# A change to a kernel

A Trainium2 kernel in raw Bass. Each change is traced through the code before it is run; then its result is given, and at the end why.

## The inputs

From the reference program:

~~~python
kernel_name = 'mk_early_fusion_d1_tok_img768_r4_377022'
~~~

The reference program's inputs, by name, type and shape:

~~~text
x: float32 [32, 3, 64, 64]
txt: float32 [32, 32, 192]
L0_tok_gamma: float32 [3840]
L0_tok_beta: float32 [3840]
L0_tok_W: float32 [3840, 192]
L0_tok_b: float32 [192]
L0_attn_w_qkv: float32 [192, 576]
L0_attn_w_proj: float32 [192, 192]
L0_attn_b_proj: float32 [192]
L0_attn_temperature: float32 [12, 1, 1]
L0_ffn_b2: float32 [192]
L0_ffn_W1: int32 [768, 192]
L0_ffn_b1: int32 [768]
L0_ffn_W2: int32 [192, 768]
L0_ffn_gelu_lut: int32 [64]
~~~

## The kernel

This version passes the check below. Parts that the changes do not touch are left out, as marked.

~~~python
from contextlib import ExitStack
import concourse.bass as bass
from concourse import mybir
ALU = mybir.AluOpType
ACT = mybir.ActivationFunctionType
AX = mybir.AxisListType
F32 = mybir.dt.float32
BF16 = mybir.dt.bfloat16
I32 = mybir.dt.int32
ds = bass.ds
P = 128
NB = 32
NTOK = 48
NPATCH = 4
E = 192
EC = 96
C2 = E // EC
T = NTOK // 4
TT = NPATCH
NROW = NB * NTOK
PIX = 16
WIN = PIX + 2
CH = 3
ROWS = CH * WIN
KC = 2 * ROWS
NCH = WIN // 2
NWIN = WIN * ROWS
CF = 6
PATCH_DIM = PIX * PIX * 15
SHIFTS = ((0, 0), (0, -1), (0, 1), (-1, 0), (1, 0))
NS = len(SHIFTS)
ORDER = (0, 1, 2, 3, 4)
HEADS = 12
D = 16
PAIRS = HEADS // 2
KPAD = 64
SCALE = D ** -0.5
NI = NB // 2
EPS = 1e-5
F = 768
FC = F // P
SIGN = (1, 3, 5)
LUT = 64
GT = 4
NG = T // GT
NORM_ACT = 3
NGT = GT * P
MAGIC = 1.5 * 2.0 ** 23
S_IN = 0.02
M1 = 0.02 * 0.01 / 0.05
S_OUT = 0.01 * 0.01
LUT_SHIFT = 118
ZP_G = 120.0
SLOT_OF = (0, 2, 1)
W1_BANKS, W2_BANKS = (2, 4, 5), (5, 6, 7)
Y_BANKS = (0, 1, 3, 7, 0, 1)
HID_BANKS = (4, 5, 6, 0, 1)
B_QK, B_S, B_V, B_X, B_PT, B_O = 0, 1, 3, 4, 5, 7
def later(i, n):
    return not isinstance(i, int) or i >= n
def exists(i):
    return not isinstance(i, int) or 0 <= i < NI
def placement(s, par):
    oy, ox = SHIFTS[s]
    first = 1 + ox
    dx = first + (par - first) % 2
    return dx - first, (dx - par) // 2, par * ROWS + 1 + oy
def build(nc, x, txt, gamma, beta, w_tok, b_tok, w_qkv, w_proj, b_proj, temp, b2, w1, b1, w2, lut, out):
    with ExitStack() as ctx:
        def sb(name, shape, dt=F32):
            return ctx.enter_context(nc.sbuf_tensor(name, shape, dt))
        def sem(name):
            return ctx.enter_context(nc.semaphore(name))
        ps = ctx.enter_context(nc.psum_tensor("ps", [P, 8, 512], F32))
        psb = ps.bitcast(BF16) if hasattr(ps, "bitcast") else ps[:, :, :].bitcast(BF16)
        ident = sb("ident", [P, P])
# ... lines 77 to 107 left out
        hn = sb("hn", [P, T, E])
# ... lines 109 to 111 left out
        hnt = sb("hnt", [EC, C2, NB * KPAD])
        wqkv = sb("wqkv", [EC, C2, 3 * E])
# ... lines 114 to 116 left out
        qs = sb("qs", [P, 2, 3, 2 * KPAD])
        vb = sb("vb", [P, 2, PAIRS, 2, 2, D])
        kc = wa_mem[:, 3000:3000 + 2 * 3 * NTOK].rearrange("p (b s k) -> p b s k", b=2, s=3)
# ... lines 120 to 190 left out
        brow_ready = sem("brow_ready")
        we_ready = sem("we_ready")
        tok_ps = sem("tok_ps")
        h_ready = sem("h_ready")
# ... lines 195 to 197 left out
        hnt_ready = sem("hnt_ready")
# ... lines 199 to 202 left out
        proj_ps, q_ready, kc_ready, k_ready, v_ready = (
            sem(n) for n in ("proj_ps", "q_ready", "kc_ready", "k_ready", "v_ready"))
        scores_ps, masked, max_ready, shifted, probs_ready = (
            sem(n) for n in ("scores_ps", "masked", "max_ready", "shifted", "probs_ready"))
# ... lines 207 to 212 left out
        y_ps, h2_ready, ln2v, ln2s, qb_ready, h2_bias = (
            sem(n) for n in ("y_ps", "h2_ready", "ln2v", "ln2s", "qb_ready", "h2_bias"))
# ... lines 215 to 221 left out
        def window(t):
            lo, hi = max(0, PIX * t - 1), min(64, PIX * t + PIX + 1)
            return xs_rows[:, :, lo:hi], lo - (PIX * t - 1), hi - lo
        def of_window(tile, d0, n):
            return tile.rearrange("p (x r) -> p r x", x=WIN)[:, :, d0:d0 + n]
        count_flat = count[:, :, :, :].rearrange("p x c y -> p (x c y)")
        hnt_tok = hnt[:, :, :].rearrange("p c (b n) -> p c b n", n=KPAD)[:, :, :, 0:NTOK].rearrange(
            "p c b (t q) -> p c t b q", q=4)
# ... lines 230 to 233 left out
        def squares(t):
            return ps[:, 4 + 2 * (t % 2):6 + 2 * (t % 2), :].rearrange("p b k -> p (b k)")[:, 0:NWIN]
        def xt_copy(eng, copy, t, done):
            for c0 in range(0, NCH, 3):
                j = 3 * t + c0 // 3
                eng.wait_ge(xt_ps, j + 1)
                copy(xt[:, t, c0:c0 + 3, :], ps[0:KC, j % 3, 0:3 * P].rearrange("p (c k) -> p c k", c=3)).then_inc(done, 1)
        def place_weights(eng, s):
            eng.wait_ge(wa_zero[s], 1)
            for par in range(2):
                px, ch, at = placement(s, par)
                for c in range(CH):
                    p0 = at + WIN * c
                    eng.dma_start(wa[p0:p0 + PIX, s, ch:ch + 8, :],
                                  w_rows[:, px:PIX:2, s * CH + c, :]).then_inc(w_in[s], 16)
        def hnt_copy(act, t, n):
            act.wait_ge(hnt_ps, n + 1)
            nc.scalar.copy(hnt_tok[:, :, t], ps[0:EC, n % 2, 0:2 * P].rearrange("p (c b q) -> p c b q", c=2, q=4)).then_inc(hnt_ready, 1)
        def layernorm_stats(tiles, then):
            for t in tiles:
                ins = nc.vector.bn_stats(stats[:, t, :], h[:, t])
            then(ins)
            for t in tiles:
                ins = nc.vector.bn_aggr(mv[:, t, :], stats[:, t, :])
            then(ins)
        def normalize(t):
            nc.vector.tensor_scalar(hn[:, t], h[:, t], mv[:, t, 0:1], rstd[:, t:t + 1],
                                    ALU.subtract, ALU.mult).then_inc(hn_ready, 1)
        def turn(pe, t, n):
            pe.wait_ge(hn_ready, (t - TT if t >= TT else T - TT + t) + 1)
            if n >= 2:
                pe.wait_ge(hnt_ready, n - 1)
            for c in range(C2):
                last = nc.tensor.transpose(ps[0:EC, n % 2, c * P:(c + 1) * P], hn[:, t, c * EC:(c + 1) * EC], ident[:, :])
            last.then_inc(hnt_ps, 1)
        block = ctx.enter_context(nc.Block())
        @block.sync
        def _(sp):
            sp.wait_ge(gb_zero, 1)
            sp.dma_start(gb[0:PIX, 0], gamma.rearrange("(y k) -> y k", y=PIX)).then_inc(gb_in, 16)
# ... lines 274 to 276 left out
                lo, hi = max(0, PIX * q - 1), min(64, PIX * q + PIX + 1)
                r0 = lo - (PIX * q - 1)
                sp.dma_start(xs_mem[q:P:NPATCH, :].rearrange("p (c r) -> p c r", c=CH)[:, :, r0 * 64:(r0 + hi - lo) * 64],
                             x[:, :, lo:hi, :].rearrange("b c r x -> b c (r x)")).then_inc(x_in, 16)
            for n, s in enumerate(ORDER):
                place_weights(sp, s)
                if n == 1:
                    sp.dma_start(h[:, TT:T, :], txt.rearrange("b (q t) e -> (b q) t e", t=T - TT)).then_inc(txt_in, 16)
            sp.dma_start(btok[:, :], b_tok.unsqueeze(0)).then_inc(btok_in, 16)
            for a, b, at in ((0, E, 0), (E + P, 2 * E, E), (E, E + P, 2 * P), (2 * E, 3 * E, 2 * E)):
                sp.dma_start(wqkv[:, :, at:at + b - a],
                             w_qkv.rearrange("(c p) n -> p c n", p=EC)[:, :, a:b]).then_inc(wqkv_in, 16)
            sp.dma_start(tempb[:, :], temp.rearrange("h a b -> (a b h)").partition_broadcast(P)).then_inc(temp_in, 16)
            sp.dma_start(bp[:, :], b_proj.partition_broadcast(P)).then_inc(bp_in, 16)
            sp.dma_start(wp[:, :, :], w_proj.rearrange("(c p) n -> p c n", p=EC)).then_inc(wp_in, 16)
            sp.dma_start(lutb[:, :], lut.partition_broadcast(P)).then_inc(lut_in, 16)
            sp.dma_start(b1i[:, :], b1.rearrange("(p i) -> p i", i=FC)).then_inc(b1_in, 16)
            sp.dma_start(w1i[:, :, :], w1.rearrange("(p i) e -> p i e", i=FC)).then_inc(w1_in, 16)
            sp.dma_start(b2b[:, :], b2.partition_broadcast(P)).then_inc(b2_in, 16)
            sp.dma_start(w2i[:, :, :], w2.rearrange("(c p) n -> p c n", p=EC)).then_inc(w2_in, 16)
            for gi in range(NG):
                if gi < NG - 1:
# ... lines 299 to 307 left out
        def _(pool):
            nstep = [0]
            def then(ins):
                nstep[0] += 1
                ins.then_inc(pool_step, 1)
                pool.wait_ge(pool_step, nstep[0])
# ... lines 314 to 347 left out
            for n in range(1, NS):
                pool.wait_ge(wg_ready, n + 1)
                gp.tensor_tensor(we[:, CF:], we[:, CF:], wg[:, n % 2], ALU.add).then_inc(we_pool, 1)
                pool.wait_ge(we_pool, n)
            pool.wait_ge(temp_in, 16)
            then(gp.tensor_tensor(dmask[:, :, :], eye[:, :].unsqueeze(1).broadcast_to([P, HEADS, NTOK]),
                                  tempb[:, :].unsqueeze(2).broadcast_to([P, HEADS, NTOK]), ALU.mult))
            gp.tensor_scalar(dmask[:, :, :], dmask[:, :, :], -1.0, 1.0, ALU.mult, ALU.add).then_inc(dmask_ready, 1)
            pool.wait_ge(bp_in, 16)
            pool.wait_ge(hn_ready, T - TT)
            def add_bias(lo, hi):
                gp.tensor_tensor(h[:, lo:hi], h[:, lo:hi], bp[:, :].unsqueeze(1).broadcast_to([P, hi - lo, E]),
                                 ALU.add).then_inc(h_bias, 1)
            add_bias(TT, T)
            def shift(i, buf):
                pool.wait_ge(max_ready, i + 1)
                gp.tensor_tensor(sm[:, buf], sm[:, buf],
                                 mx[:, buf].unsqueeze(2).broadcast_to([P, HEADS, NTOK]),
                                 ALU.subtract).then_inc(shifted, 1)
            def divide(i, buf):
                pool.wait_ge(rs_ready, i + 1)
                gp.tensor_tensor(pr[:, buf, :, 0:NTOK], pr[:, buf, :, 0:NTOK],
                                 rs[:, buf].unsqueeze(2).broadcast_to([P, HEADS, NTOK]),
                                 ALU.mult).then_inc(divided, 1)
            def own_keys(i, buf):
                pool.wait_ge(kc_ready, 4 * (i + 1))
                if later(i, 2):
                    pool.wait_ge(scores_ps, i - 1)
                gp.tensor_tensor(ks[:, buf], kc[:, buf].unsqueeze(2).broadcast_to([P, 3, 4, NTOK]),
                                 own_head[:, :].unsqueeze(1).unsqueeze(3).broadcast_to([P, 3, 4, NTOK]),
                                 ALU.mult).then_inc(k_ready, 1)
            def step(i, buf):
                if exists(i):
                    shift(i, buf)
                if exists(i - 1):
                    divide(i - 1, 1 - buf)
                if exists(i + 2):
                    own_keys(i + 2, buf)
# ... lines 386 to 396 left out
            def add_constant(gi):
                pool.wait_ge(qn_ready, NORM_ACT * (gi + 1))
                pool.wait_ge(qn_dve, (GT - NORM_ACT) * (gi + 1))
                r = slice(GT * gi, GT * gi + GT)
                gp.tensor_tensor(h[:, r], h[:, r], cb[:, :].unsqueeze(1).broadcast_to([P, GT, E]),
                                 ALU.add).then_inc(h2_bias, 1)
                pool.wait_ge(h2_bias, gi + 1)
            def add_residual(gi):
                for k in range(2):
                    pool.wait_ge(yo_scaled, 2 * gi + k + 1)
                    r = slice(GT * gi + 2 * k, GT * gi + 2 * k + 2)
                    gp.tensor_tensor(yo[:, r], yo[:, r], h[:, r], ALU.add).then_inc(y_ready, 1)
# ... lines 409 to 414 left out
        def _(act):
# ... lines 416 to 422 left out
            def square(t):
                act.wait_ge(centred, 2 * (t + 1))
                if t >= 2:
                    act.wait_ge(sq_summed, t - 1)
                a.square(squares(t), xc[:, t]).then_inc(sq_ready, 1)
            def centre(t):
                src, d0, n = window(t)
                act.wait_ge(mean_ready, t + 1)
                ins = a.activation(of_window(xc[:, t], d0, n), src, ACT.Identity, bias=mean_t[:, t:t + 1])
                if d0 > 0 or n < WIN:
                    col = 0 if d0 > 0 else WIN - 1
                    ins.then_inc(centred, 1)
                    a.activation(xc[:, t, col * ROWS:col * ROWS + ROWS], zcol[:, :], ACT.Identity,
                                 bias=mean_t[:, t:t + 1]).then_inc(centred, 1)
                else:
                    ins.then_inc(centred, 2)
# ... lines 439 to 448 left out
            def times_gamma(n, s):
                act.wait_ge(w_in[s], 16 * 6)
                if n >= 3:
                    act.wait_ge(we_pool, n - 2)
                for k in range(NCH - CF):
                    dst = we[:, CF + k] if n == 0 else wg[:, n % 2, k]
                    ins = a.activation(dst, wa[:, s, CF + k], ACT.Copy, scale=gbp[:, 0, s, CF + k:CF + k + 1])
                ins.then_inc(wg_ready, 1)
# ... lines 457 to 473 left out
            def w_copy(n, banks):
                act.wait_ge(wt_ps, n + 1)
                if n < FC:
                    a.copy(w1t[:, :, n, :], psb[0:EC, banks[n % 3], 0:2 * P].rearrange("p (c k) -> p c k", c=2)).then_inc(wt_ready, 1)
                else:
                    a.mul(w2t[:, n - FC, :], psb[:, banks[n % 3], 0:E], 0.5 if n - FC in SIGN else 1.0).then_inc(wt_ready, 1)
            for u in range(2):
                act.wait_ge(lnv_ready, 2 + u)
                a.sqrt(rstd[:, 2 * u:2 * u + 2], rstd[:, 2 * u:2 * u + 2]).then_inc(lns_ready, 1)
                if u == 0:
                    for t in range(TT + 4, T):
                        hnt_copy(act, t, t - TT)
                    act.wait_ge(w2_in, 16)
                    a.copy(w2b[:, :, :], w2i[:, :, :]).then_inc(w_cast, 1)
                    hnt_copy(act, 0, T - TT)
                    hnt_copy(act, 1, T - TT + 1)
                    for n in range(FC):
                        w_copy(n, W1_BANKS)
            act.wait_ge(lns_ready, 3)
            a.activation(warm[:, :], rstd[:, 0:1], ACT.Exp).then_inc(exp_table, 1)
            hnt_copy(act, 2, T - TT + 2)
            hnt_copy(act, 3, T - TT + 3)
            def q_copy(i, buf, bank=B_QK):
                act.wait_ge(kc_ready, 4 * (i + 1))
                if later(i, 2):
                    act.wait_ge(scores_ps, i - 1)
                for m in range(2):
                    at = slice(KPAD * m, KPAD * m + NTOK)
                    src = ps[:, bank, 0:2 * EC].rearrange("p (s k) -> p s k", s=2)[:, :, m * NTOK:(m + 1) * NTOK]
                    a.mul(qs[KPAD * m:KPAD * m + KPAD, buf, 0:2, at], src[0:KPAD], SCALE).then_inc(q_ready, 1)
                    a.mul(qs[KPAD * m:KPAD * m + KPAD, buf, 2, at], src[KPAD:P, 0], SCALE).then_inc(q_ready, 1)
            def v_copy(i, buf):
                act.wait_ge(pv_ps, i + 1)
                if later(i, 2):
                    act.wait_ge(o_ps, i - 1)
                for m in range(2):
                    for eo in range(2):
                        a.copy(vb[KPAD * eo:KPAD * eo + KPAD, buf, :, m, eo, 0:D],
                               ps[KPAD * m:KPAD * m + KPAD, B_V, 0:E].rearrange(
                                   "p (j e d) -> p j e d", e=2, d=D)[:, :, eo]).then_inc(v_ready, 1)
            def exp(i, buf):
                act.wait_ge(shifted, i + 1)
                if later(i, 2):
                    act.wait_ge(pt_ps, i - 1)
                a.activation(pr[:, buf, :, 0:NTOK], sm[:, buf], ACT.Exp).then_inc(probs_ready, 1)
            def stage(i, buf):
                if later(i, 2):
                    act.wait_ge(pv_ps, i - 1)
                a.copy(hp[:, buf], hnt[:, :, ds(i * 2 * KPAD, 2 * KPAD)]).then_inc(hp_ready, 1)
            def pt_copy(i, buf):
                act.wait_ge(pt_ps, i + 1)
                if later(i, 2):
                    act.wait_ge(o_ps, i - 1)
                a.copy(pt[:, buf], ps[:, B_PT:B_PT + 2, :].rearrange("p b k -> p (b k)")[:, 0:PAIRS * P].rearrange(
                    "p (j m k) -> p j m k", j=PAIRS, m=2)[:, :, :, 0:NTOK]).then_inc(pt_ready, 1)
            def aot_copy(i):
                act.wait_ge(o_ps, i + 1)
                o = ps[0:EC, B_O, 0:C2 * 2 * NTOK].rearrange("p (c m k) -> p c m k", c=2, m=2)
                for c in range(C2):
                    a.copy(aot_img[:, c, :, ds(2 * i, 2), :].rearrange("p t m q -> p m t q"),
                           o[:, c].rearrange("p m (t q) -> p m t q", q=4)).then_inc(aot_ready, 1)
            act.wait_ge(pads_zero, 5)
            q_copy(0, 0)
            q_copy(1, 1, B_X)
            stage(0, 0)
            for n in range(FC, 2 * FC):
                w_copy(n, W2_BANKS)
            act.wait_ge(wsum_bank, 1)
            a.copy(wsum[:, :], ps[:, B_O, 0:E]).then_inc(wsum_ps, 1)
            def step(i, buf):
                if exists(i - 3):
                    aot_copy(i - 3)
                if exists(i - 2):
                    pt_copy(i - 2, buf)
                if exists(i):
                    exp(i, buf)
                if exists(i + 2):
                    q_copy(i + 2, buf)
                if exists(i + 1):
                    stage(i + 1, 1 - buf)
                if exists(i):
                    v_copy(i, buf)
            for i in range(4):
                step(i, i % 2)
            with act.Fori(4, NI - 3, 2) as i:
                step(i, 0)
                step(i + 1, 1)
            step(NI - 2, 0)
            step(NI - 1, 1)
            a.sqrt(warm[:, :], rstd[:, 0:1]).then_inc(sqrt_table, 1)
            for i in range(NI, NI + 3):
                step(i, i % 2)
            n_steps = act.value_load(steps_i[0:1, 0:1], min_val=0, max_val=LUT)
            def ln2_std(gi):
                act.wait_ge(ln2v, gi + 1)
                a.sqrt(rstd[:, GT * gi:GT * gi + GT], rstd[:, GT * gi:GT * gi + GT]).then_inc(ln2s, 1)
            def ln2_norm(gi):
                act.wait_ge(rq_ready, 2 * (gi + 1))
                if gi >= 2:
                    act.wait_ge(qb_ready, gi - 1)
                for k in range(NORM_ACT):
                    t = GT * gi + k
                    a.activation(qn[:, gi % 2, k], h[:, t], ACT.Identity, bias=bq[:, t:t + 1],
                                 scale=rq[:, t:t + 1]).then_inc(qn_ready, 1)
            def qt_copy(gi):
                act.wait_ge(qt_ps, gi + 1)
                if gi >= 2:
                    act.wait_ge(f1_ps, FC * (gi - 1))
                a.copy(qt[:, gi % 2], psb[0:EC, 2, :].rearrange("p (c k) -> p c k", c=2)).then_inc(qt_ready, 1)
            def signs(gi, chunks=SIGN):
                for n in chunks:
                    job = FC * gi + n
                    act.wait_ge(f1_ps, job + 1)
                    if gi >= 2:
                        act.wait_ge(f2_ps, 2 * (gi - 1))
                    with act.If(n_steps < 2):
                        a.activation(g[:, gi % 2, n, :], ps[:, HID_BANKS[job % len(HID_BANKS)], :], ACT.Sign,
                                     bias=afast[:, n:n + 1]).then_inc(g_act, 1)
            def scale_out(gi):
                for k in range(2):
                    act.wait_ge(f2_ps, 2 * gi + k + 1)
                    r = slice(GT * gi + 2 * k, GT * gi + 2 * k + 2)
                    a.activation(yo[:, r], ps[:, 7 if k else 3, 0:2 * E].rearrange("p (t e) -> p t e", t=2), ACT.Copy,
                                 scale=sfin[:, 0:1]).then_inc(yo_scaled, 1)
# ... lines 598 to 613 left out
        def _(dve):
            v = nc.vector
            nstep = [0]
            def then(ins):
                nstep[0] += 1
                ins.then_inc(dve_step, 1)
                dve.wait_ge(dve_step, nstep[0])
# ... lines 621 to 643 left out
            def variance(t):
                dve.wait_ge(sq_ready, t + 1)
                v.scalar_tensor_tensor(squares(t), squares(t), 1.0, count_flat, ALU.mult, ALU.mult,
                                       accum_out=var_t[:, t:t + 1]).then_inc(sq_summed, 1)
            def fold(n, s):
                dve.wait_ge(w_in[s], 16 * 6)
                for ch in range(CF):
                    scale = gbp[:, 0, s, ch:ch + 1]
                    if n == 0:
                        ins = v.tensor_scalar(we[:, ch], wa[:, s, ch], scale, None, ALU.mult)
                    else:
                        ins = v.scalar_tensor_tensor(we[:, ch], wa[:, s, ch], scale, we[:, ch], ALU.mult, ALU.add)
                    if n == NS - 1:
                        ins.then_inc(we_ready, 1)
                    elif ch == CF - 1:
                        then(ins)
# ... lines 660 to 681 left out
            def steps_of_table():
                dve.wait_ge(lut_in, 16)
                dve.wait_ge(b1_in, 16)
                dve.wait_ge(pads_zero, 5)
                v.tensor_copy(b1f[:, :], b1i[:, :])
                v.tensor_copy(kf[:, :], kidx[:, :])
                then(v.tensor_copy(lf[:, :], lutb[:, :]))
                v.memset(df[:, 0:1], 0.0)
                v.tensor_tensor(df[:, 1:LUT], lf[:, 1:LUT], lf[:, 0:LUT - 1], ALU.subtract)
                v.tensor_tensor(lcol[:, 2:3], lf[:, LUT - 1:LUT], lf[:, 0:1], ALU.subtract)
                then(v.tensor_scalar(th0[:, :], kf[:, :], 250.0, -250.0 * LUT_SHIFT - 125.0, ALU.mult, ALU.add))
                then(v.tensor_scalar(thr[:, :], th0[:, :], M1, MAGIC, ALU.mult, ALU.add))
                then(v.tensor_scalar(thr[:, :], thr[:, :], MAGIC - LUT_SHIFT, None, ALU.subtract))
                then(v.tensor_tensor(thr[:, :], thr[:, :], kf[:, :], ALU.is_lt))
                then(v.tensor_tensor(thr[:, :], thr[:, :], th0[:, :], ALU.add))
                then(v.tensor_scalar(nz[:, :], df[:, :], 0.0, None, ALU.not_equal))
                then(v.tensor_reduce(lcol[:, 0:1], nz[:, :], AX.X, ALU.add))
                then(v.tensor_tensor(nz[:, :], nz[:, :], thr[:, :], ALU.mult))
                then(v.tensor_reduce(lcol[:, 1:2], nz[:, :], AX.X, ALU.add))
                then(v.tensor_copy(steps_i[:, :], lcol[:, 0:1]))
                then(v.tensor_scalar(tfast[:, :], b1f[:, :], -1.0, lcol[:, 1:2], ALU.mult, ALU.add))
                v.tensor_scalar(afast[:, :], tfast[:, :], -1.0, 0.5, ALU.mult, ALU.add)
                v.tensor_tensor(tall[:, :, :], thr[:, :].unsqueeze(1).broadcast_to([P, FC, LUT]),
                                b1f[:, :].unsqueeze(2).broadcast_to([P, FC, LUT]), ALU.subtract)
                then(v.tensor_scalar(lcol[:, 3:4], lcol[:, 0:1], 1.5, None, ALU.is_gt))
                v.tensor_scalar(lcol[:, 4:5], lcol[:, 2:3], -1.0, 1.0, ALU.mult, ALU.add)
                then(v.tensor_scalar(lcol[:, 5:6], lcol[:, 3:4], -0.5, 0.5, ALU.mult, ALU.add))
                v.tensor_tensor(lcol[:, 6:7], lcol[:, 4:5], lcol[:, 3:4], ALU.mult)
                then(v.tensor_tensor(lcol[:, 7:8], lcol[:, 5:6], lcol[:, 2:3], ALU.mult))
                v.tensor_scalar(sfin[:, :], lcol[:, 6:7], lcol[:, 2:3], S_OUT, ALU.add, ALU.mult)
                then(v.tensor_scalar(cbf[:, :], lcol[:, 7:8], lf[:, 0:1], ZP_G, ALU.add, ALU.add))
                then(v.tensor_scalar(cbf[:, :], cbf[:, :], S_OUT, None, ALU.mult))
            dve.wait_ge(brow_ready, 1)
            for u in range(2):
                r = slice(2 * u, 2 * u + 2)
                for t in range(2 * u, 2 * u + 2):
                    dve.wait_ge(tok_ps, t + 1)
                    v.scalar_tensor_tensor(h[:, t], ps[:, 4 + t, 0:E], rstd_t[:, t:t + 1], brow[:, :],
                                           ALU.mult, ALU.add).then_inc(h_ready, 1)
                dve.wait_ge(h_ready, 2 * u + 2)
                layernorm_stats(range(2 * u, 2 * u + 2), then)
                v.tensor_scalar(rstd[:, r], mv[:, r, 1], EPS, None, ALU.add).then_inc(lnv_ready, 1)
                dve.wait_ge(lns_ready, 2 + u)
                then(v.reciprocal(rstd[:, r], rstd[:, r]))
                for t in range(2 * u, 2 * u + 2):
                    normalize(t)
                if u == 0:
                    steps_of_table()
            dve.wait_ge(dmask_ready, 1)
            def k_copy(i, buf, bank=B_QK):
                dve.wait_ge(proj_ps, i + 1)
                if later(i, 2):
                    dve.wait_ge(k_ready, i - 1)
                for m in range(2):
                    src = ps[:, bank, EC:3 * EC].rearrange("p (s k) -> p s k", s=2)[:, :, m * NTOK:(m + 1) * NTOK]
                    v.tensor_copy(kc[KPAD * m:KPAD * m + KPAD, buf, 1:3], src[KPAD:P]).then_inc(kc_ready, 1)
                    v.tensor_copy(kc[KPAD * m:KPAD * m + KPAD, buf, 0], src[0:KPAD, 1]).then_inc(kc_ready, 1)
            def mask(i, buf):
                dve.wait_ge(scores_ps, i + 1)
                if later(i, 2):
                    dve.wait_ge(probs_ready, i - 1)
                v.tensor_tensor(sm[:, buf].rearrange("p (s n) k -> p s (n k)", s=3),
                                ps[:, B_S:B_S + 2, :].rearrange("p b (s k) -> p (b s) k", s=2)[:, 0:3, 0:4 * NTOK],
                                dmask[:, :, :].rearrange("p (s n) k -> p s (n k)", s=3), ALU.mult).then_inc(masked, 1)
            def row_max(i, buf):
                dve.wait_ge(masked, i + 1)
                v.tensor_reduce(mx[:, buf], sm[:, buf], AX.X, ALU.max).then_inc(max_ready, 1)
            def row_sum(i, buf):
                dve.wait_ge(probs_ready, i + 1)
                if later(i, 2):
                    dve.wait_ge(divided, i - 1)
                v.tensor_reduce(rs[:, buf], pr[:, buf, :, 0:NTOK], AX.X, ALU.add).then_inc(summed, 1)
                dve.wait_ge(summed, i + 1)
                v.reciprocal(rs[:, buf], rs[:, buf]).then_inc(rs_ready, 1)
            dve.wait_ge(ready, 2)
            k_copy(0, 0)
            k_copy(1, 1, B_X)
            mask(0, 0)
            row_max(0, 0)
            def step(i, buf):
                if exists(i + 2):
                    k_copy(i + 2, buf)
                if exists(i + 1):
                    mask(i + 1, 1 - buf)
                    row_max(i + 1, 1 - buf)
                row_sum(i, buf)
            for i in range(4):
                step(i, i % 2)
# ... lines 770 to 778 left out
            dve.wait_ge(h_bias, 2)
            def residual(u):
                r = slice(2 * u, 2 * u + 2)
                dve.wait_ge(y_ps, u + 1)
                v.tensor_tensor(h[:, r], h[:, r], ps[:, Y_BANKS[u], 0:2 * E].rearrange("p (t e) -> p t e", t=2),
                                ALU.add).then_inc(h2_ready, 1)
                dve.wait_ge(h2_ready, u + 1)
                for t in range(2 * u, 2 * u + 2):
                    v.bn_stats(stats[:, t, :], h[:, t]).then_inc(stats_ready, 1)
            def variances(gi):
                r = slice(GT * gi, GT * gi + GT)
                dve.wait_ge(stats_ready, GT * (gi + 1))
                for t in range(GT * gi, GT * gi + GT):
                    ins = v.bn_aggr(mv[:, t, :], stats[:, t, :])
                then(ins)
                v.tensor_scalar(rstd[:, r], mv[:, r, 1], EPS, None, ALU.add).then_inc(ln2v, 1)
            def factors(gi):
                r = slice(GT * gi, GT * gi + GT)
                dve.wait_ge(ln2s, gi + 1)
                then(v.reciprocal(rq[:, r], rstd[:, r]))
                then(v.tensor_scalar(rq[:, r], rq[:, r], 1.0 / S_IN, None, ALU.mult))
                v.scalar_tensor_tensor(bq[:, r], mv[:, r, 0], -1.0, rq[:, r], ALU.mult, ALU.mult).then_inc(rq_ready, 2)
                dve.wait_ge(rq_ready, 2 * (gi + 1))
            def normalize_last(gi):
                for k in range(NORM_ACT, GT):
                    t = GT * gi + k
                    v.tensor_scalar(qn[:, gi % 2, k], h[:, t], rq[:, t:t + 1], bq[:, t:t + 1],
                                    ALU.mult, ALU.add).then_inc(qn_dve, 1)
            def quantize(gi):
                dve.wait_ge(qn_dve, (GT - NORM_ACT) * (gi + 1))
                dve.wait_ge(qn_ready, NORM_ACT * (gi + 1))
                then(v.tensor_scalar(qr[:, gi % 2], qn[:, gi % 2], -128.0, 127.0, ALU.max, ALU.min))
                if gi >= 2:
                    dve.wait_ge(qt_ps, gi - 1)
                v.tensor_scalar(qb[:, gi % 2], qr[:, gi % 2], MAGIC, MAGIC, ALU.add, ALU.subtract).then_inc(qb_ready, 1)
# ... lines 814 to 843 left out
            def finish(gi):
                dve.wait_ge(h2_bias, gi + 1)
                for k in range(2):
                    r = slice(GT * gi + 2 * k, GT * gi + 2 * k + 2)
                    dve.wait_ge(f2_ps, 2 * gi + k + 1)
                    v.scalar_tensor_tensor(yo[:, r], ps[:, 7 if k else 3, 0:2 * E].rearrange("p (t e) -> p t e", t=2),
                                           sfin[:, 0:1], h[:, r], ALU.mult, ALU.add).then_inc(y_last, 1)
# ... lines 851 to 853 left out
            factors(0)
            normalize_last(0)
            residual(2)
            quantize(0)
            residual(3)
            variances(1)
            factors(1)
            normalize_last(1)
            residual(4)
            residual(5)
            variances(2)
            quantize(1)
            factors(2)
            normalize_last(2)
            steps_of(0)
# ... lines 869 to 873 left out
        def _(pe):
            mm = nc.tensor.matmul
            tr = nc.tensor.transpose
            def keep_clock(n, bank):
                for _ in range(n):
                    mm(ps[:, bank, 0:P], ones[:, :], ones[:, :], start=True, stop=True)
# ... lines 880 to 894 left out
            def turn_windows(t):
                pe.wait_ge(centred, 2 * (t + 1))
                for c0 in range(0, NCH, 3):
                    j = 3 * t + c0 // 3
                    if 3 <= j < 6:
                        pe.wait_ge(xt_dve, j - 2)
                    elif j >= 6:
                        pe.wait_ge(xt_act, j - 5)
                    for k in range(3):
                        last = tr(ps[0:KC, j % 3, k * P:(k + 1) * P], xc[:, t, (c0 + k) * KC:(c0 + k + 1) * KC], ident[:, :])
                    last.then_inc(xt_ps, 1)
            def bias_row(n, s):
                pe.wait_ge(w_in[s], 16 * 6)
                for ch in range(NCH):
                    j = (n * NCH + ch) % 4
                    last = mm(ps[32 * j:32 * j + 32, 3, 0:E], gbp[:, 1, s, ch:ch + 1].broadcast_to([KC, 32]), wa[:, s, ch],
                              start=(n == 0 and ch < 4), stop=(n == NS - 1 and ch >= NCH - 4),
                              tile_position=(0, 32 * j), skip_group_check=True)
                if n == NS - 1:
                    last.then_inc(bpart_ps, 1)
# ... lines 915 to 923 left out
            for t in range(TT):
# ... lines 925 to 934 left out
                if t == 0:
                    pe.wait_ge(bpart_ready, 1)
                    pe.wait_ge(btok_in, 16)
                    mm(ps[:, 3, 0:E], ones[:, :], bpart[:, :], start=True, stop=False)
                    mm(ps[:, 3, 0:E], ones[0:1, :], btok[:, :], start=False, stop=True).then_inc(brow_ps, 1)
                if t == 2:
                    turn(pe, 0, T - TT)
                    turn(pe, 1, T - TT + 1)
            def turn_weights(n, banks):
                if n % FC >= 3:
                    pe.wait_ge(wt_ready, n - 2)
                bank = banks[n % 3]
                for c in range(C2):
                    if n < FC:
                        last = tr(psb[0:EC, bank, c * P:(c + 1) * P], w1b[:, n, c * EC:(c + 1) * EC], identb[:, :])
                    else:
                        last = tr(psb[:, bank, c * EC:(c + 1) * EC], w2b[:, c, n - FC:F:FC], identb[0:EC, 0:EC])
                last.then_inc(wt_ps, 1)
            pe.wait_ge(w_cast, 1)
            pe.wait_ge(ready, 2)
            pe.wait_ge(h_ready, 2)
            for n in range(FC):
                turn_weights(n, W1_BANKS)
                keep_clock(1, 3)
            keep_clock(6, 3)
            for t in range(2, TT):
                turn(pe, t, T - TT + t)
            keep_clock(4, 2)
            pe.wait_ge(wqkv_in, 16 * 4)
            pe.wait_ge(hnt_ready, T)
            pe.wait_ge(pads_zero, 5)
            def project(i, buf, bank=B_QK):
                if later(i, 2):
                    pe.wait_ge(q_ready, 4 * i)
                for m in range(3):
                    for c in range(C2):
                        last = mm(ps[:, bank, m * EC:(m + 1) * EC], wqkv[:, c, m * P:(m + 1) * P],
                                  hnt[:, c, ds(i * 2 * KPAD, 2 * KPAD)].rearrange("p (m k) -> p m k", m=2)[:, :, 0:NTOK], start=(c == 0), stop=(c == 1))
                last.then_inc(proj_ps, 1)
            def project_values(i, buf):
                pe.wait_ge(hp_ready, i + 1)
                if later(i, 1):
                    pe.wait_ge(v_ready, 4 * i)
                for c in range(C2):
                    last = mm(ps[:, B_V, 0:E], hp[:, buf, c], wqkv[:, c, 2 * E:3 * E], start=(c == 0), stop=(c == 1))
                last.then_inc(pv_ps, 1)
            def scores(i, buf):
                pe.wait_ge(q_ready, 4 * (i + 1))
                pe.wait_ge(k_ready, i + 1)
                if later(i, 1):
                    pe.wait_ge(masked, i)
                for n, slot in enumerate(SLOT_OF):
                    last = mm(ps[:, B_S + n // 2, (n % 2) * 256:(n % 2) * 256 + 4 * NTOK], qs[:, buf, slot],
                              ks[:, buf, slot].rearrange("p n k -> p (n k)"), start=True, stop=True)
                last.then_inc(scores_ps, 1)
            def turn_probs(i, buf):
                pe.wait_ge(divided, i + 1)
                if later(i, 1):
                    pe.wait_ge(pt_ready, i)
                for j in range(PAIRS):
                    last = tr(ps[:, B_PT + j // 4, (j % 4) * P:(j % 4) * P + P],
                              pr[:, buf, 2 * j:2 * j + 2, :].rearrange("p e k -> p (e k)"), ident[:, :])
                last.then_inc(pt_ps, 1)
            def values(i, buf):
                pe.wait_ge(pt_ready, i + 1)
                pe.wait_ge(v_ready, 4 * (i + 1))
                if later(i, 1):
                    pe.wait_ge(aot_ready, 2 * i)
                for c in range(C2):
                    for m in range(2):
                        for k in range(3):
                            j = 3 * c + k
                            last = mm(ps[32 * k:32 * k + 32, B_O, (2 * c + m) * NTOK:(2 * c + m + 1) * NTOK],
                                      vb[:, buf, j, m].rearrange("p e d -> p (e d)"), pt[:, buf, j, m],
                                      start=True, stop=True, tile_position=(0, 32 * k))
                last.then_inc(o_ps, 1)
            project(0, 0)
            project(1, 1, B_X)
            scores(0, 0)
            pe.wait_ge(w_cast, 2)
            for n in range(FC, 2 * FC):
                turn_weights(n, W2_BANKS)
            pe.wait_ge(wt_ready, 2 * FC)
            for n in range(FC):
                last = mm(ps[:, B_O, 0:E], onesb[:, 1 if n in SIGN else 0], w2t[:, n], start=(n == 0), stop=(n == FC - 1))
            last.then_inc(wsum_bank, 1)
            def step(i, buf):
                if exists(i + 2):
                    project(i + 2, buf)
                if exists(i + 1):
                    scores(i + 1, 1 - buf)
                if exists(i):
                    project_values(i, buf)
                if exists(i - 2):
                    values(i - 2, buf)
                if exists(i - 1):
                    turn_probs(i - 1, 1 - buf)
            for i in range(4):
                if i == 2:
                    pe.wait_ge(wsum_ps, 1)
                step(i, i % 2)
            with pe.Fori(4, NI - 3, 2) as i:
                step(i, 0)
                step(i + 1, 1)
            for i in range(NI - 2, NI + 2):
                step(i, i % 2)
            keep_clock(3, B_QK)
            pe.wait_ge(aot_ready, 2 * NI)
            pe.wait_ge(wp_in, 16)
            for u in range(T // 2):
                if u >= 4:
                    pe.wait_ge(h2_ready, u - 3)
                for t in range(2):
                    tile = 2 * u + t
                    for c in range(C2):
                        last = mm(ps[:, Y_BANKS[u], t * E:(t + 1) * E], aot[:, c, tile * P:(tile + 1) * P], wp[:, c],
                                  start=(c == 0), stop=(c == 1))
                last.then_inc(y_ps, 1)
            def turn_q(gi):
                pe.wait_ge(qb_ready, gi + 1)
                if gi >= 1:
                    pe.wait_ge(qt_ready, gi)
                for c in range(C2):
                    for k in range(GT):
                        last = tr(psb[0:EC, 2, (GT * c + k) * P:(GT * c + k + 1) * P],
                                  qb[:, gi % 2, k, c * EC:(c + 1) * EC], identb[:, :])
                last.then_inc(qt_ps, 1)
            def wait_steps(gi, n):
                mine = [k for k in range(FC) if (k in SIGN) == (n in SIGN)]
                pe.wait_ge(g_act if n in SIGN else g_dve, len(mine) * gi + mine.index(n) + 1)
            def ffn_in(gi, chunks=range(FC)):
                pe.wait_ge(qt_ready, gi + 1)
                for n in chunks:
                    job = FC * gi + n
                    if job >= len(HID_BANKS):
                        wait_steps(*divmod(job - len(HID_BANKS), FC))
                    elif HID_BANKS[job] in Y_BANKS:
                        pe.wait_ge(h2_ready, T // 2)
                    for c in range(C2):
                        last = mm(ps[:, HID_BANKS[job % len(HID_BANKS)], :], w1t[:, c, n], qt[:, gi % 2, c, :],
                                  start=(c == 0), stop=(c == 1))
                    last.then_inc(f1_ps, 1)
            def ffn_out(gi):
                pe.wait_ge(h2_ready, 4)
                pe.wait_ge(g_dve, (FC - len(SIGN)) * (gi + 1))
                pe.wait_ge(g_act, len(SIGN) * (gi + 1))
                for k in range(2):
                    if gi >= 1:
                        pe.wait_ge(yo_scaled, 2 * (gi - 1) + k + 1)
                    for t in range(2):
                        for n in range(FC):
                            last = mm(ps[:, 7 if k else 3, t * E:(t + 1) * E], g[:, gi % 2, n, (2 * k + t) * P:(2 * k + t + 1) * P],
                                      w2t[:, n], start=(n == 0), stop=(n == FC - 1))
                    last.then_inc(f2_ps, 1)
            turn_q(0)
            pe.wait_ge(h2_ready, 3)
            keep_clock(6, 3)
            ffn_in(0, range(FC - 1))
            keep_clock(5, 3)
            turn_q(1)
            keep_clock(4, 3)
            ffn_in(0, (FC - 1,))
            ffn_in(1)
# ... lines 1098 to 1102 left out
_INS = ["x", "txt", "L0_tok_gamma", "L0_tok_beta", "L0_tok_W", "L0_tok_b", "L0_attn_w_qkv", "L0_attn_w_proj",
        "L0_attn_b_proj", "L0_attn_temperature", "L0_ffn_b2", "L0_ffn_W1", "L0_ffn_b1", "L0_ffn_W2",
        "L0_ffn_gelu_lut"]
def kernel(**inputs):
# ... lines 1107 to 1112 left out
    for name in _INS:
        a = _np.ascontiguousarray(inputs[name])
        arrays[f"in_{name}"] = a
        args.append(nc.dram_tensor(f"in_{name}", a.shape, _mybir.dt.from_np(a.dtype), kind="ExternalInput").ap())
    args.append(nc.dram_tensor("out_h", (NB, NTOK, E), F32, kind="ExternalOutput").ap())
# ... lines 1118 to 1121 left out
~~~

## The check

Each version is built for the chip and then run in the instruction-level simulator with its race detector on. The run must end, and the outputs must be finite and agree with the reference within bounds. A version can fail by a data race, a semaphore race, a deadlock, NaN or inf, wrong values, a read of memory that it has not written, or a refusal by the build. The simulator fills memory that was never written with NaN and refuses most reads of bytes that still belong to an earlier tile.

## Change 1, to the kernel above

~~~diff
--- before.py
+++ after.py
@@ -52,10 +52,10 @@
 LUT_SHIFT = 118
 ZP_G = 120.0
 SLOT_OF = (0, 2, 1)
-W1_BANKS, W2_BANKS = (2, 4, 5), (5, 6, 7)
+W1_BANKS, W2_BANKS = (4, 5, 6), (5, 6, 7)
 Y_BANKS = (0, 1, 3, 7, 0, 1)
 HID_BANKS = (4, 5, 6, 0, 1)
-B_QK, B_S, B_V, B_X, B_PT, B_O = 0, 1, 3, 4, 5, 7
+B_QK, B_QK2, B_S, B_V, B_PT, B_O = 0, 1, 2, 4, 5, 7
 def later(i, n):
     return not isinstance(i, int) or i >= n
 def exists(i):
@@ -248,7 +248,7 @@
                                   w_rows[:, px:PIX:2, s * CH + c, :]).then_inc(w_in[s], 16)
         def hnt_copy(act, t, n):
             act.wait_ge(hnt_ps, n + 1)
-            nc.scalar.copy(hnt_tok[:, :, t], ps[0:EC, n % 2, 0:2 * P].rearrange("p (c b q) -> p c b q", c=2, q=4)).then_inc(hnt_ready, 1)
+            nc.scalar.copy(hnt_tok[:, :, t], ps[0:EC, n % 3, 0:2 * P].rearrange("p (c b q) -> p c b q", c=2, q=4)).then_inc(hnt_ready, 1)
         def layernorm_stats(tiles, then):
             for t in tiles:
                 ins = nc.vector.bn_stats(stats[:, t, :], h[:, t])
@@ -261,10 +261,10 @@
                                     ALU.subtract, ALU.mult).then_inc(hn_ready, 1)
         def turn(pe, t, n):
             pe.wait_ge(hn_ready, (t - TT if t >= TT else T - TT + t) + 1)
-            if n >= 2:
-                pe.wait_ge(hnt_ready, n - 1)
+            if n >= 3:
+                pe.wait_ge(hnt_ready, n - 2)
             for c in range(C2):
-                last = nc.tensor.transpose(ps[0:EC, n % 2, c * P:(c + 1) * P], hn[:, t, c * EC:(c + 1) * EC], ident[:, :])
+                last = nc.tensor.transpose(ps[0:EC, n % 3, c * P:(c + 1) * P], hn[:, t, c * EC:(c + 1) * EC], ident[:, :])
             last.then_inc(hnt_ps, 1)
         block = ctx.enter_context(nc.Block())
         @block.sync
@@ -280,7 +280,7 @@
                              x[:, :, lo:hi, :].rearrange("b c r x -> b c (r x)")).then_inc(x_in, 16)
             for n, s in enumerate(ORDER):
                 place_weights(sp, s)
-                if n == 1:
+                if n == 3:
                     sp.dma_start(h[:, TT:T, :], txt.rearrange("b (q t) e -> (b q) t e", t=T - TT)).then_inc(txt_in, 16)
             sp.dma_start(btok[:, :], b_tok.unsqueeze(0)).then_inc(btok_in, 16)
             for a, b, at in ((0, E, 0), (E + P, 2 * E, E), (E, E + P, 2 * P), (2 * E, 3 * E, 2 * E)):
@@ -370,7 +370,7 @@
                                  rs[:, buf].unsqueeze(2).broadcast_to([P, HEADS, NTOK]),
                                  ALU.mult).then_inc(divided, 1)
             def own_keys(i, buf):
-                pool.wait_ge(kc_ready, 4 * (i + 1))
+                pool.wait_ge(kc_ready, 2 * (i + 2 - buf))
                 if later(i, 2):
                     pool.wait_ge(scores_ps, i - 1)
                 gp.tensor_tensor(ks[:, buf], kc[:, buf].unsqueeze(2).broadcast_to([P, 3, 4, NTOK]),
@@ -493,15 +493,15 @@
             a.activation(warm[:, :], rstd[:, 0:1], ACT.Exp).then_inc(exp_table, 1)
             hnt_copy(act, 2, T - TT + 2)
             hnt_copy(act, 3, T - TT + 3)
-            def q_copy(i, buf, bank=B_QK):
-                act.wait_ge(kc_ready, 4 * (i + 1))
+            def q_copy(i):
+                act.wait_ge(kc_ready, 2 * (i + 2))
                 if later(i, 2):
-                    act.wait_ge(scores_ps, i - 1)
+                    act.wait_ge(scores_ps, i)
+                q = ps[:, B_QK, 0:4 * EC].rearrange("p (s b m k) -> p b s m k", s=2, b=2, m=2)
                 for m in range(2):
-                    at = slice(KPAD * m, KPAD * m + NTOK)
-                    src = ps[:, bank, 0:2 * EC].rearrange("p (s k) -> p s k", s=2)[:, :, m * NTOK:(m + 1) * NTOK]
-                    a.mul(qs[KPAD * m:KPAD * m + KPAD, buf, 0:2, at], src[0:KPAD], SCALE).then_inc(q_ready, 1)
-                    a.mul(qs[KPAD * m:KPAD * m + KPAD, buf, 2, at], src[KPAD:P, 0], SCALE).then_inc(q_ready, 1)
+                    rows, at = slice(KPAD * m, KPAD * m + KPAD), slice(KPAD * m, KPAD * m + NTOK)
+                    a.mul(qs[rows, :, 0:2, at], q[0:KPAD, :, :, m], SCALE).then_inc(q_ready, 1)
+                    a.mul(qs[rows, :, 2, at], q[KPAD:P, :, 0, m], SCALE).then_inc(q_ready, 1)
             def v_copy(i, buf):
                 act.wait_ge(pv_ps, i + 1)
                 if later(i, 2):
@@ -533,8 +533,7 @@
                     a.copy(aot_img[:, c, :, ds(2 * i, 2), :].rearrange("p t m q -> p m t q"),
                            o[:, c].rearrange("p m (t q) -> p m t q", q=4)).then_inc(aot_ready, 1)
             act.wait_ge(pads_zero, 5)
-            q_copy(0, 0)
-            q_copy(1, 1, B_X)
+            q_copy(0)
             stage(0, 0)
             for n in range(FC, 2 * FC):
                 w_copy(n, W2_BANKS)
@@ -547,8 +546,8 @@
                     pt_copy(i - 2, buf)
                 if exists(i):
                     exp(i, buf)
-                if exists(i + 2):
-                    q_copy(i + 2, buf)
+                if exists(i + 2) and buf == 0:
+                    q_copy(i + 2)
                 if exists(i + 1):
                     stage(i + 1, 1 - buf)
                 if exists(i):
@@ -560,9 +559,10 @@
                 step(i + 1, 1)
             step(NI - 2, 0)
             step(NI - 1, 1)
+            step(NI, 0)
+            step(NI + 1, 1)
             a.sqrt(warm[:, :], rstd[:, 0:1]).then_inc(sqrt_table, 1)
-            for i in range(NI, NI + 3):
-                step(i, i % 2)
+            step(NI + 2, 0)
             n_steps = act.value_load(steps_i[0:1, 0:1], min_val=0, max_val=LUT)
             def ln2_std(gi):
                 act.wait_ge(ln2v, gi + 1)
@@ -728,14 +728,15 @@
                 if u == 0:
                     steps_of_table()
             dve.wait_ge(dmask_ready, 1)
-            def k_copy(i, buf, bank=B_QK):
-                dve.wait_ge(proj_ps, i + 1)
+            def k_copy(i):
+                dve.wait_ge(proj_ps, i + 2)
                 if later(i, 2):
-                    dve.wait_ge(k_ready, i - 1)
+                    dve.wait_ge(k_ready, i)
+                k = ps[:, B_QK:B_QK2 + 1, 2 * EC:4 * EC].rearrange("p s (b m k) -> p b s m k", b=2, m=2)
                 for m in range(2):
-                    src = ps[:, bank, EC:3 * EC].rearrange("p (s k) -> p s k", s=2)[:, :, m * NTOK:(m + 1) * NTOK]
-                    v.tensor_copy(kc[KPAD * m:KPAD * m + KPAD, buf, 1:3], src[KPAD:P]).then_inc(kc_ready, 1)
-                    v.tensor_copy(kc[KPAD * m:KPAD * m + KPAD, buf, 0], src[0:KPAD, 1]).then_inc(kc_ready, 1)
+                    rows = slice(KPAD * m, KPAD * m + KPAD)
+                    v.tensor_copy(kc[rows, :, 1:3], k[KPAD:P, :, :, m]).then_inc(kc_ready, 1)
+                    v.tensor_copy(kc[rows, :, 0], k[0:KPAD, :, 1, m]).then_inc(kc_ready, 1)
             def mask(i, buf):
                 dve.wait_ge(scores_ps, i + 1)
                 if later(i, 2):
@@ -754,13 +755,12 @@
                 dve.wait_ge(summed, i + 1)
                 v.reciprocal(rs[:, buf], rs[:, buf]).then_inc(rs_ready, 1)
             dve.wait_ge(ready, 2)
-            k_copy(0, 0)
-            k_copy(1, 1, B_X)
+            k_copy(0)
             mask(0, 0)
             row_max(0, 0)
             def step(i, buf):
-                if exists(i + 2):
-                    k_copy(i + 2, buf)
+                if exists(i + 2) and buf == 0:
+                    k_copy(i + 2)
                 if exists(i + 1):
                     mask(i + 1, 1 - buf)
                     row_max(i + 1, 1 - buf)
@@ -857,9 +857,9 @@
             quantize(0)
             residual(3)
             variances(1)
+            residual(4)
             factors(1)
             normalize_last(1)
-            residual(4)
             residual(5)
             variances(2)
             quantize(1)
@@ -952,25 +952,27 @@
                 last.then_inc(wt_ps, 1)
             pe.wait_ge(w_cast, 1)
             pe.wait_ge(ready, 2)
-            pe.wait_ge(h_ready, 2)
+            pe.wait_ge(h_ready, 3)
+            pe.wait_ge(brow_ready, 1)
             for n in range(FC):
                 turn_weights(n, W1_BANKS)
                 keep_clock(1, 3)
             keep_clock(6, 3)
             for t in range(2, TT):
                 turn(pe, t, T - TT + t)
-            keep_clock(4, 2)
+            keep_clock(4, 3)
             pe.wait_ge(wqkv_in, 16 * 4)
             pe.wait_ge(hnt_ready, T)
             pe.wait_ge(pads_zero, 5)
-            def project(i, buf, bank=B_QK):
+            def project(i):
                 if later(i, 2):
-                    pe.wait_ge(q_ready, 4 * i)
-                for m in range(3):
+                    pe.wait_ge(q_ready, 2 * i)
+                for m, (bank, at) in enumerate(((B_QK, 0), (B_QK, 2 * EC), (B_QK2, 2 * EC))):
                     for c in range(C2):
-                        last = mm(ps[:, bank, m * EC:(m + 1) * EC], wqkv[:, c, m * P:(m + 1) * P],
-                                  hnt[:, c, ds(i * 2 * KPAD, 2 * KPAD)].rearrange("p (m k) -> p m k", m=2)[:, :, 0:NTOK], start=(c == 0), stop=(c == 1))
-                last.then_inc(proj_ps, 1)
+                        last = mm(ps[:, bank, at:at + 2 * EC], wqkv[:, c, m * P:(m + 1) * P],
+                                  hnt[:, c, ds(i * 2 * KPAD, 4 * KPAD)].rearrange("p (m k) -> p m k", m=4)[:, :, 0:NTOK],
+                                  start=(c == 0), stop=(c == 1))
+                last.then_inc(proj_ps, 2)
             def project_values(i, buf):
                 pe.wait_ge(hp_ready, i + 1)
                 if later(i, 1):
@@ -979,7 +981,7 @@
                     last = mm(ps[:, B_V, 0:E], hp[:, buf, c], wqkv[:, c, 2 * E:3 * E], start=(c == 0), stop=(c == 1))
                 last.then_inc(pv_ps, 1)
             def scores(i, buf):
-                pe.wait_ge(q_ready, 4 * (i + 1))
+                pe.wait_ge(q_ready, 2 * (i + 2 - buf))
                 pe.wait_ge(k_ready, i + 1)
                 if later(i, 1):
                     pe.wait_ge(masked, i)
@@ -1008,8 +1010,7 @@
                                       vb[:, buf, j, m].rearrange("p e d -> p (e d)"), pt[:, buf, j, m],
                                       start=True, stop=True, tile_position=(0, 32 * k))
                 last.then_inc(o_ps, 1)
-            project(0, 0)
-            project(1, 1, B_X)
+            project(0)
             scores(0, 0)
             pe.wait_ge(w_cast, 2)
             for n in range(FC, 2 * FC):
@@ -1019,12 +1020,14 @@
                 last = mm(ps[:, B_O, 0:E], onesb[:, 1 if n in SIGN else 0], w2t[:, n], start=(n == 0), stop=(n == FC - 1))
             last.then_inc(wsum_bank, 1)
             def step(i, buf):
-                if exists(i + 2):
-                    project(i + 2, buf)
+                if exists(i + 2) and buf == 0:
+                    project(i + 2)
                 if exists(i + 1):
                     scores(i + 1, 1 - buf)
                 if exists(i):
                     project_values(i, buf)
+                if isinstance(i, int) and i >= NI:
+                    keep_clock(2, B_QK)
                 if exists(i - 2):
                     values(i - 2, buf)
                 if exists(i - 1):
@@ -1038,12 +1041,12 @@
                 step(i + 1, 1)
             for i in range(NI - 2, NI + 2):
                 step(i, i % 2)
-            keep_clock(3, B_QK)
+            keep_clock(4, B_QK)
             pe.wait_ge(aot_ready, 2 * NI)
             pe.wait_ge(wp_in, 16)
-            for u in range(T // 2):
-                if u >= 4:
-                    pe.wait_ge(h2_ready, u - 3)
+            def out_proj(u):
+                if Y_BANKS[u] in Y_BANKS[:u]:
+                    pe.wait_ge(h2_ready, Y_BANKS.index(Y_BANKS[u]) + 1)
                 for t in range(2):
                     tile = 2 * u + t
                     for c in range(C2):
@@ -1069,7 +1072,7 @@
                     if job >= len(HID_BANKS):
                         wait_steps(*divmod(job - len(HID_BANKS), FC))
                     elif HID_BANKS[job] in Y_BANKS:
-                        pe.wait_ge(h2_ready, T // 2)
+                        pe.wait_ge(h2_ready, T // 2 - Y_BANKS[::-1].index(HID_BANKS[job]))
                     for c in range(C2):
                         last = mm(ps[:, HID_BANKS[job % len(HID_BANKS)], :], w1t[:, c, n], qt[:, gi % 2, c, :],
                                   start=(c == 0), stop=(c == 1))
@@ -1086,9 +1089,10 @@
                             last = mm(ps[:, 7 if k else 3, t * E:(t + 1) * E], g[:, gi % 2, n, (2 * k + t) * P:(2 * k + t + 1) * P],
                                       w2t[:, n], start=(n == 0), stop=(n == FC - 1))
                     last.then_inc(f2_ps, 1)
+            for u in range(T // 2 - 1):
+                out_proj(u)
             turn_q(0)
-            pe.wait_ge(h2_ready, 3)
-            keep_clock(6, 3)
+            out_proj(T // 2 - 1)
             ffn_in(0, range(FC - 1))
             keep_clock(5, 3)
             turn_q(1)
~~~

### Trace

1. The diff, in order.
   - Constants: `W1_BANKS` (2,4,5) to (4,5,6). `B_X` goes, `B_QK2`=1 arrives, `B_S` 1 to 2 (banks 2-3), `B_V` 3 to 4.
   - `hnt_copy`/`turn`: bank `n % 2` to `n % 3`; wait `hnt_ready` n-1 to n-2, from n=3.
   - SP: the `txt` DMA moves from n==1 to n==3.
   - `own_keys`: new `kc_ready` count.
   - ACT: `q_copy(i)` serves a pair and is called at buf 0; steps NI and NI+1 move ahead of the warm `sqrt`.
   - DVE: `k_copy(i)` serves a pair; `residual(4)` moves ahead of `factors(1)`.
   - PE: `h_ready` 3 and `brow_ready` before W1; `keep_clock(4, 3)`; paired `project`; `scores` count; extra `keep_clock` on bank 0; `out_proj` split around `turn_q(0)`; the `h2_ready` 3 wait goes; `ffn_in` bank waits loosen.

2. Layout of the paired projection. `hnt[:, c, ds(i*128, 256)]` viewed as m=4, k=64 and cut to 48 gives 192 columns. The last pair is i=14: 1792+256=2048=NB*KPAD, in bounds. The m=0 group goes to bank 0 columns 0:192, m=1 to bank 0 columns 192:384, m=2 to bank 1 columns 192:384. Each output stays inside one bank. The second start in bank 0 clears has_written bits, as the Trainium skill's PSUM page says, but m=0 has already finished both its matmuls, so no sum is lost.

3. Do the copies pick the same numbers as before? Old q slots 0:2 were rows 0:64 of m=0,1 and slot 2 was rows 64:128 of m=0. New `q` splits 384 as s(2) b(2) m(2) k(48): s=0 is m=0, s=1 is m=1, b is the buffer. `q[0:KPAD, :, :, m]` is [64,2,2,48] and the target `qs[rows, :, 0:2, at]` is [64,2,2,48]. For keys, s=0 is bank 0 192:384 (m=1) and s=1 is bank 1 192:384 (m=2): `kc[.., 1:3]` from rows 64:128 and slot 0 from rows 0:64 of s=1, as before. Each operand has a partition dim and three free dims, fp32, read from PSUM into SBUF. Values and shapes agree.

4. Counts. `k_copy` makes 4 `kc_ready` per pair, `q_copy` 4 `q_ready`.
   - i=0: proj_ps 2 (`then_inc(proj_ps, 2)`), `kc_ready` 4, `q_ready` 4.
   - own_keys/scores, i=0: 2*2=4; i=1, buf 1: 2*2=4; i=2: 8; i=3: 8; i=15: 32, which is 8 pairs times 4.
   - `project(2)` waits `q_ready` 4; `project(14)` waits 28, seven pairs.
   
   Could ACT read bank 0 while DVE does? `q_copy` waits 2*(i+2), all four key copies, so no collision. `project` overwriting bank 1 follows `q_ready`, which follows `kc_ready`. That closes the DVE read too.

5. Reuse of both-buffer tiles. `q_copy(2)` writes both halves of `qs` and waits `scores_ps` 2, so scores 0 and 1 are over. `k_copy(2)` waits `k_ready` 2, so both own_keys have read `kc`. `own_keys(3)` waits scores_ps 2, so `ks[1]` is free.

6. Does pairing make a cycle? Take even step i. PE `project(i+2)` needs `q_copy(i)`, ACT step i-2. DVE `k_copy(i+2)` needs that project and own_keys(i+1), Pool step i-1. PE `scores(i+1)` needs `k_ready` i+2 (Pool step i-1) and mask(i), DVE step i-1. ACT `q_copy(i+2)` needs `scores(i+1)`, PE step i, which needs nothing from ACT step i. PE step i-1's `turn_probs(i-2)` needs Pool step i-1's divide, fed by DVE step i-2. PE `project_values(i)` needs ACT step i-1. Every edge goes to an earlier step or earlier place. Prologue and Fori (4..12, pairs 6..14) keep that pattern; odd steps lose the call on PE, ACT and DVE alike.

7. Bank handover at the start. W1 now begins in banks 4, 5, 6, which hold token tiles 0, 1, 2 (`ps[:, 4 + t, 0:E]`). `h_ready` 3 says DVE has read exactly those. Can DVE reach tile 2 without W1? It needs lns_ready 2 (ACT's sqrt at u=0, before `w_copy`), the table inputs and tok_ps 3, issued before; the printed lines show no need of W1. The keep_clock on bank 3 follows `brow_ready`.

8. W2 starts at n=6,7,8 with no `wt_ready` wait, in banks 5,6,7, while W1 n=4,5 used 5,6. PE has waited `hnt_ready` 12, whose copies 10 and 11 come after all six W1 `w_copy` calls in ACT's queue, strict FIFO by the Trainium skill's TensorE page, and `q_ready` after that. Bank 7 was read for tile 3 before `normalize(3)`, hence before `hnt_ready` 12. `B_V`=4 and scores in 2-3 are likewise behind it.

9. Three-way transposes. n=3 waits 1, n=8 (bank 2) waits 6, covering copy 5; n=11 waits 9, covering copy 8. Copies run in n order on ACT. What guards bank 2 at n=2, against the last `xt_copy` (j=11, bank 2)? The `turn` call for n=2 and the waits around it lie in the left-out PE lines 915-934, as would any keep_clock on bank 2. The old n=0 and n=1 also needed a guard against j=9 and 10, and whether it counts up to j=11 is not shown. This stays a residual risk. Where `wa_zero` is produced, relevant to the later txt DMA, is also mostly left out; the printed SP lines only delay it.

10. Tail. Extra `keep_clock(2, B_QK)` runs at steps 16 and 17, after `scores(15)` waited `q_ready` 32, so bank 0 has no reader left. ACT steps 16 and 17 only copy, and they precede the sqrt; PE's values(15) still gets pt_ready 16.

11. `out_proj`: u=4 (bank 0) waits h2_ready 1, u=5 (bank 1) waits 2. `turn_q(0)` before u=5 needs `quantize(0)`, which DVE runs after `residual(2)` (y_ps 3, already issued); `residual(5)` comes later. `residual(4)` needs y_ps 5, issued before `turn_q(0)`. No cycle. `turn_q` writes bank 2, whose scores reader ended before `aot_ready` 32.

12. With the h2_ready 3 wait gone, is bank 3 written by `keep_clock(5, 3)` while `residual(2)` reads it? `ffn_in(0, range(5))` runs first: job 3 (bank 0) waits 6-1=5, job 4 (bank 1) waits 6-0=6. All residuals are done before that keep_clock. Jobs 0-2 use banks 4-6, idle since `aot_ready`.

13. Weighing: the riskiest new access is `project` overwriting banks 0 and 1 for a pair read by two engines, closed by `pe.wait_ge(q_ready, 2 * i)` through `act.wait_ge(kc_ready, 2 * (i + 2))`. The only open point is bank 2 at n=2 in unseen lines, where a PSUM race would be the failure. The forecast is a pass.

Verdict before the run: it passes the check (chance of passing: 80 in 100).

### Result

The version passed the check.

## Why change 1 passed

A near version failed with a data race:

~~~text
PsumBankConflict: PSUM bank conflict (core 0): Activation READ(ps) and the earlier DVE READ(ps) both use PSUM bank 0, partitions 64-95, and nothing orders them: the earlier instruction is DVE instruction #133 and engine Activation is only synchronized with DVE instructions through #130.
Prior Instruction I-989 : DVE TensorCopy out=[dt.float32@wa_mem_set+556152:[[8640, 64], [1, 96]]] in=[dt.float32@ps_set+262480:[[4096, 64], [2048, 2], [1, 48]]]  update:S[kc_ready]++1
Current Instruction I-427 : ACT Activation out=[dt.float32@qs_set+256:[[768, 64], [1, 48]]] in=[dt.float32@ps_set+262144:[[4096, 64], [1, 48]], 0, 0.25, 0] func=ActivationFunctionType.Identity  update:S[q_ready]++1
~~~

From that version to this one (the hunks that bear on the fault; 5 others are left out):

~~~diff
--- before.py
+++ after.py
@@ -494,14 +494,13 @@
             hnt_copy(act, 2, T - TT + 2)
             hnt_copy(act, 3, T - TT + 3)
-            def q_copy(i, buf):
-                act.wait_ge(kc_ready, 4 * (i + 1))
+            def q_copy(i):
+                act.wait_ge(kc_ready, 2 * (i + 2))
                 if later(i, 2):
-                    act.wait_ge(scores_ps, i - 1)
+                    act.wait_ge(scores_ps, i)
+                q = ps[:, B_QK, 0:4 * EC].rearrange("p (s b m k) -> p b s m k", s=2, b=2, m=2)
                 for m in range(2):
-                    at = slice(KPAD * m, KPAD * m + NTOK)
-                    at_pair = (2 * buf + m) * NTOK
-                    src = ps[:, B_QK, 0:4 * EC].rearrange("p (s k) -> p s k", s=2)[:, :, at_pair:at_pair + NTOK]
-                    a.mul(qs[KPAD * m:KPAD * m + KPAD, buf, 0:2, at], src[0:KPAD], SCALE).then_inc(q_ready, 1)
-                    a.mul(qs[KPAD * m:KPAD * m + KPAD, buf, 2, at], src[KPAD:P, 0], SCALE).then_inc(q_ready, 1)
+                    rows, at = slice(KPAD * m, KPAD * m + KPAD), slice(KPAD * m, KPAD * m + NTOK)
+                    a.mul(qs[rows, :, 0:2, at], q[0:KPAD, :, :, m], SCALE).then_inc(q_ready, 1)
+                    a.mul(qs[rows, :, 2, at], q[KPAD:P, :, 0, m], SCALE).then_inc(q_ready, 1)
             def v_copy(i, buf):
                 act.wait_ge(pv_ps, i + 1)
@@ -535,6 +534,5 @@
                            o[:, c].rearrange("p m (t q) -> p m t q", q=4)).then_inc(aot_ready, 1)
             act.wait_ge(pads_zero, 5)
-            q_copy(0, 0)
-            q_copy(1, 1)
+            q_copy(0)
             stage(0, 0)
             for n in range(FC, 2 * FC):
@@ -731,13 +729,13 @@
                     steps_of_table()
             dve.wait_ge(dmask_ready, 1)
-            def k_copy(i, buf):
-                dve.wait_ge(proj_ps, i + 1)
+            def k_copy(i):
+                dve.wait_ge(proj_ps, i + 2)
                 if later(i, 2):
-                    dve.wait_ge(k_ready, i - 1)
+                    dve.wait_ge(k_ready, i)
+                k = ps[:, B_QK:B_QK2 + 1, 2 * EC:4 * EC].rearrange("p s (b m k) -> p b s m k", b=2, m=2)
                 for m in range(2):
-                    at = 2 * EC + (2 * buf + m) * NTOK
-                    src = ps[:, B_QK:B_QK2 + 1:B_QK2 - B_QK, at:at + NTOK]
-                    v.tensor_copy(kc[KPAD * m:KPAD * m + KPAD, buf, 1:3], src[KPAD:P]).then_inc(kc_ready, 1)
-                    v.tensor_copy(kc[KPAD * m:KPAD * m + KPAD, buf, 0], src[0:KPAD, 1]).then_inc(kc_ready, 1)
+                    rows = slice(KPAD * m, KPAD * m + KPAD)
+                    v.tensor_copy(kc[rows, :, 1:3], k[KPAD:P, :, :, m]).then_inc(kc_ready, 1)
+                    v.tensor_copy(kc[rows, :, 0], k[0:KPAD, :, 1, m]).then_inc(kc_ready, 1)
             def mask(i, buf):
                 dve.wait_ge(scores_ps, i + 1)
@@ -758,11 +756,10 @@
                 v.reciprocal(rs[:, buf], rs[:, buf]).then_inc(rs_ready, 1)
             dve.wait_ge(ready, 2)
-            k_copy(0, 0)
-            k_copy(1, 1)
+            k_copy(0)
             mask(0, 0)
             row_max(0, 0)
             def step(i, buf):
-                if exists(i + 2):
-                    k_copy(i + 2, buf)
+                if exists(i + 2) and buf == 0:
+                    k_copy(i + 2)
                 if exists(i + 1):
                     mask(i + 1, 1 - buf)
~~~

The riskiest point is bank 0. One projection now leaves the queries and some of the keys of two iterations (four images) there, and ACT and DVE both read it.

`q_copy` opens with `act.wait_ge(kc_ready, 2 * (i + 2))`. For i=0 that is 4, and the paired `k_copy(0)` makes exactly four increments, so every DVE read of the pair ends before ACT's first. `project` then waits `q_ready` at `2 * i`, which follows those copies.

The near version also put two iterations' results in bank 0 but copied them one iteration at a time. `act.wait_ge(kc_ready, 4 * (i + 1))` let `q_copy(0, 0)` start after iteration 0's four key copies, while DVE went on with `k_copy(1, 1)`. The message fits: DVE #133 reads column 262480-262144=336=2*EC+3*NTOK, which is buf 1, m=1. ACT reads column 0 into `qs` offset 256, buf 0 slot 2, synchronized only through #130.

The rule comes from the message and the PSUM page, which counts two engines' reads of one bank and quadrant as a collision. The kernel before the change kept the first two iterations apart, in `B_QK` and `B_X`.

On a chip. No chip run of this version is shown, and a pass in the simulator leaves that open.

The trace in hindsight. The forecast was right. Step 4 decided it: "`q_copy` waits 2*(i+2), all four key copies", which is 4 for i=0 and 32 for i=14.

Step 3 is false in a detail: "Each operand has a partition dim and three free dims". The copies of `qs[rows, :, 2, at]` and `kc[rows, :, 0]` are [64,2,48], two free dims; the shapes still match.

Step 9 left bank 2 at n=2 open because those PE lines are left out; the pass settles it for the simulator. Step 7 took the issue of tok_ps 3 from left-out lines as well.

To carry over. When a change makes one PSUM bank hold the results of two iterations, check that the semaphore count before the second engine's read covers the first engine's reads for both iterations, even where both only read.
